# A change to a kernel

A Trainium2 kernel in Tile. Each change is traced through the code before it is run; then its result is given, and at the end why.

## The inputs

From the reference program:

~~~python
kernel_name = 'mk_recurrent_d2_jaxref_r8_5a699d'
~~~

The reference program's inputs, by name, type and shape:

~~~text
L0_attn_x: float32 [1, 1024, 256]
L0_attn_wq: float32 [256, 256]
L0_attn_wk: float32 [256, 64]
L0_attn_wv: float32 [256, 64]
L0_attn_wo: float32 [256, 256]
L0_ffn_gate: float32 [256, 32]
L0_ffn_gate_up_proj: float32 [32, 256, 192]
L0_ffn_down_proj: float32 [32, 96, 256]
L1_attn_W_qkv: float32 [256, 8192]
L1_attn_W_z: float32 [256, 4096]
L1_attn_W_b: float32 [256, 32]
L1_attn_W_a: float32 [256, 32]
L1_attn_conv_w: float32 [8192, 4]
L1_attn_dt_bias: float32 [32]
L1_attn_A_log: float32 [32]
L1_attn_norm_w: float32 [128]
L1_attn_W_out: float32 [4096, 256]
L1_ffn_Wr: float32 [256, 8]
L1_ffn_Wg: float32 [8, 256, 176]
L1_ffn_Wu: float32 [8, 256, 176]
L1_ffn_Wd: float32 [8, 176, 256]
~~~

## The kernel

This version passes the check below. Parts that the changes do not touch are left out, as marked.

~~~python
from contextlib import ExitStack
import concourse.bass as bass
import concourse.tile as tile
from concourse import mybir
from concourse.masks import make_identity
from concourse._compat import with_exitstack
F32 = mybir.dt.float32
FR = mybir.dt.float32r
BF = mybir.dt.bfloat16
AF = mybir.ActivationFunctionType
ALU = mybir.AluOpType
AX = mybir.AxisListType
PSUM = bass.MemoryType.PSUM
# ... lines 14 to 16 left out
T, D = 1024, 256
NT = T // 128
KT = D // 128
def f32(ap):
    return ap.bitcast(F32)
class Ctx:
    pass
# ... lines 24 to 28 left out
def split_weights(nc, pool, tag, shape, loads, bufs=None, raw_bufs=None, eng=None):
    raw = pool.tile(shape, F32, tag=tag + "r", name=tag + "r", bufs=raw_bufs)
    hi = pool.tile(shape, FR, tag=tag + "h", name=tag + "h", bufs=bufs)
    lo = pool.tile(shape, FR, tag=tag + "l", name=tag + "l", bufs=bufs)
    for sel, src in loads:
        nc.sync.dma_start(sel(raw), src)
        nc.gpsimd.dma_start(sel(hi), src)
    (eng or nc.gpsimd).tensor_tensor(lo, raw, f32(hi), ALU.subtract)
    return hi, lo
def rsqrt(nc, c, out, x, n):
    nc.gpsimd.tensor_tensor(out, x, c.mhalf.to_broadcast([128, n]), ALU.pow)
def mm3(nc, out, a, b, start, stop):
    (ah, al), (bh, bl) = a, b
    nc.tensor.matmul(out, al, bh, start=start, stop=False)
    nc.tensor.matmul(out, ah, bh, start=False, stop=False)
    nc.tensor.matmul(out, ah, bl, start=False, stop=stop)
def layer_norm(nc, c, pool, x, xn):
# ... lines 46 to 61 stand in the diff
            sl = slice(512 * h, 512 * h + 512)
            nc.scalar.copy(hi[:, k, sl], p.rearrange("p a b -> p (a b)"))
            nc.vector.tensor_tensor(lo[:, k, sl], p.rearrange("p a b -> p (a b)"), f32(hi[:, k, sl]), ALU.subtract)
def topk_weights(nc, pool, logits, n, k, out, scale):
    e = pool.tile([128, NT, n], F32, tag="e", name="e")
    rest = pool.tile([128, NT, n], F32, tag="rest", name="rest")
    m8 = pool.tile([128, NT, 8], F32, tag="m8", name="m8")
    mx = pool.tile([128, NT], F32, tag="sm", name="mx")
    wide = [128, NT, n]
    nc.vector.tensor_reduce(mx, logits, AX.X, ALU.max)
    nc.vector.tensor_tensor(e, logits, mx[:, :, None].to_broadcast(wide), ALU.subtract)
# ... lines 73 to 75 left out
    nc.vector.tensor_reduce(mx, m8[:, :, 0:k], AX.X, ALU.add)
# ... lines 77 to 80 left out
    nc.vector.tensor_tensor(rest, e, rest, ALU.subtract)
    nc.vector.scalar_tensor_tensor(out, rest, scale, mx[:, :, None].to_broadcast(wide), ALU.mult, ALU.mult)
class Blocks:
    def __init__(self, nc, dram, name, NE, K, per=1):
        self.nc, self.NE, self.K = nc, NE, K
        self.scatters = []
        self.n = -(-(NT * K + NE - 1) // per) * per
        self.xs = dram.tile([self.n * 128 + 128, D], F32, name=name + "xs")
        self.ys = dram.tile([self.n * 128, D], F32, name=name + "ys")
    def clear(self, zero):
        to = self.xs.rearrange("(b p) d -> p b d", p=128)
        self.nc.sync.dma_start(to, zero[:, None, :].to_broadcast([128, self.n + 1, D]))
    def plan(self, keep, pool, p, w):
        nc, NE, K, NB = self.nc, self.NE, self.K, self.n
        I32 = mybir.dt.int32
        def tile(name, shape, dt=F32):
            return pool.tile(shape, dt, tag="pl" + name, name="pl" + name)
        self.wk = keep.tile([128, NT, K], F32, name="wk")
        self.to = keep.tile([128, NT, K], I32, name="to")
        self.of = keep.tile([128, NT, K], I32, name="of")
        self.expert = keep.tile([NB, 1], I32, name="expert")
        before = tile("before", [128, 128], BF)
        nc.gpsimd.memset(before, 1.0)
        nc.gpsimd.affine_select(before, before, [[1, 128]], ALU.is_gt, 0.0, base=0, channel_multiplier=-1)
# ... lines 105 to 122 left out
        while s < NE:
            nxt = tile(f"end{s}", [128, NE])
            nc.vector.tensor_copy(nxt[:, 0:s], end[:, 0:s])
            nc.vector.tensor_tensor(nxt[:, s:NE], end[:, s:NE], end[:, 0 : NE - s], ALU.add)
            end, s = nxt, 2 * s
        first = tile("first", [128, NE])
        nc.vector.tensor_tensor(first, end, nb, ALU.subtract)
        nc.vector.tensor_scalar(first, first, 128.0, 1.0, ALU.mult, ALU.add)
        slot = tile("slot", [128, NT, NE])
        nc.vector.tensor_tensor(slot, loc, base[:, 0:NT], ALU.add)
        nc.vector.tensor_tensor(slot, slot, first[:, None, :].to_broadcast([128, NT, NE]), ALU.add)
# ... lines 134 to 137 left out
        eq = tile("eq", [128, NT, NE])
        for k in range(K):
            nc.vector.tensor_tensor(eq, slot, s8[:, :, k : k + 1].to_broadcast([128, NT, NE]), ALU.is_equal)
            nc.vector.tensor_tensor(eq, eq, w, ALU.mult)
            nc.vector.tensor_reduce(self.wk[:, :, k], eq, AX.X, ALU.add)
        aside = tile("aside", [128, 1], I32)
        asidef = tile("asidef", [128, 1])
        nc.gpsimd.iota(aside, [[0, 1]], base=NB * 128 + 1, channel_multiplier=1)
        nc.vector.tensor_copy(asidef, aside)
        miss = tile("miss", [128, NT, K])
        nc.vector.tensor_scalar(miss, s8[:, :, 0:K], 0.5, None, ALU.is_lt)
        nc.vector.scalar_tensor_tensor(miss, miss, asidef, s8[:, :, 0:K], ALU.mult, ALU.add)
        nc.vector.tensor_scalar(self.to, miss, -1.0, None, ALU.add)
        nc.vector.tensor_scalar(self.of, s8[:, :, 0:K], -1.0, 0.0, ALU.add, ALU.max)
        num = tile("num", [NB, 1], I32)
        numf = tile("numf", [NB, 1])
        nc.gpsimd.iota(num, [[0, 1]], base=0, channel_multiplier=1)
        nc.vector.tensor_copy(numf, num)
        past = tile("past", [NB, NE])
        nc.vector.tensor_scalar(past, end[0:NB], numf, None, ALU.is_le)
        nc.vector.tensor_reduce(numf, past, AX.X, ALU.add)
        nc.vector.tensor_scalar(self.expert, numf, float(NE - 1), None, ALU.min)
    def scatter(self, tc, t, x):
        for k in range(self.K):
            ins = self.nc.gpsimd.indirect_dma_start(out=self.xs[:, :], out_offset=bass.IndirectOffsetOnAxis(ap=self.to[:, t, k : k + 1], axis=0),
                                                    in_=x, in_offset=None).ins
            for other in self.scatters:
                tc.declare_no_dep(ins, other, reason="different rows")
            self.scatters.append(ins)
        return self.scatters[-self.K :]
# ... lines 168 to 180 stand in the diff
    ytok = const.tile([128, NT, D], F32, name="ytok")
    maskm = const.tile([128, 896], BF, name="maskm")
    fo = xn = const.tile([128, NT, D], F32, name="xn")
# ... lines 184 to 192 stand in the diff
    nc.vector.memset(f32(kaug[:, :, :, 24:26]), -1.0)
    nc.vector.memset(vaug, 0.0)
    nc.vector.memset(vaug[:, :, :, 8:9], 1.0)
    with tc.tile_pool(name="l0a", bufs=1) as pa, tc.tile_pool(name="l0ap", bufs=2, space=PSUM) as pp:
        x = pa.tile([128, NT, D], F32, name="x")
        xnh = pa.tile([128, KT, T], FR, name="xnh")
        xnl = pa.tile([128, KT, T], FR, name="xnl")
        zero = pa.tile([128, D], F32, name="zero")
        nc.vector.memset(zero, 0.0)
        nc.sync.dma_start(x, x_d.rearrange("(t p) d -> p t d", p=128))
        NW = NH * HD + 2 * NKV * HD + NE
        loads = []
        off = 0
        for w, n in ((wq, 256), (wk, 64), (wv, 64), (gate, 32)):
            loads.append((lambda t, o=off, n=n: t[:, :, o : o + n], w.rearrange("(k p) n -> p k n", p=128)))
# ... lines 208 to 219 stand in the diff
                ts = slice(t * 128, t * 128 + 128)
                mm3(nc, p, (xnh[:, k, ts], xnl[:, k, ts]), (wh[:, k, :], wl[:, k, :]), k == 0, k == KT - 1)
            nc.scalar.copy(qp[:, t, :], p[:, 0:256])
            nc.scalar.copy(kp[:, t, :], p[:, 256:320])
            nc.scalar.copy(vaug[:, t, :, 0:8], p[:, 320:384].rearrange("p (h d) -> p h d", d=8))
            nc.scalar.copy(logits[:, t, :], p[:, 384:416])
    xr = const.tile([128, NT, D], F32, name="xr")
    nc.sync.dma_start(xr, x_d.rearrange("(t p) d -> p t d", p=128))
    woh = split_weights(nc, const, "wo", [128, KT, D], [(lambda t: t, wo.rearrange("(k p) n -> p k n", p=128))])
    loop = ctx.enter_context(ExitStack())
    pS = loop.enter_context(tc.tile_pool(name="pS", bufs=3, space=PSUM))
    pV = loop.enter_context(tc.tile_pool(name="pV", bufs=1, space=PSUM))
    pF = loop.enter_context(tc.tile_pool(name="pF", bufs=1, space=PSUM))
    fw = loop.enter_context(tc.tile_pool(name="fw", bufs=2))
    fh = loop.enter_context(tc.tile_pool(name="fh", bufs=2))
    at = loop.enter_context(tc.tile_pool(name="at", bufs=2))
    pl = loop.enter_context(tc.tile_pool(name="pl", bufs=1))
    def experts():
        xb, gw, dw, xT, h, hT = [{} for _ in range(6)]
        def load(b):
            xb[b] = fw.tile([128, 2, D], F32, tag="xb", name="xb", bufs=3)
            gw[b] = fw.tile([128, 2, KT, 2 * INTER], F32, tag="gw", name="gw", bufs=3)
            dw[b] = fw.tile([INTER, 2, D], F32, tag="dw", name="dw", bufs=4)
            nc.sync.dma_start(xb[b], moe.xs[256 * b : 256 * b + 256, :].rearrange("(b p) d -> p b d", p=128))
            for i in range(2):
                e = nc.sync.value_load(moe.expert[2 * b + i : 2 * b + i + 1, 0:1], min_val=0, max_val=NE - 1)
                nc.sync.dma_start(gw[b][:, i], gup[bass.ds(e, 1), :, :].rearrange("o (k p) f -> p (o k) f", p=128))
                nc.sync.dma_start(dw[b][:, i], dproj[bass.ds(e, 1), :, :].rearrange("o f d -> f (o d)"))
        def bank(name):
            return pF.tile([128, 2, 256], F32, tag="pf", name=name)
        def turn_x(b):
            p = bank("pxt")
            for i in range(2):
                for k in range(KT):
                    nc.tensor.transpose(p[:, i, 128 * k : 128 * k + 128], xb[b][:, i, 128 * k : 128 * k + 128], c.ident)
            xT[b] = fh.tile([128, 2, KT, 128], F32, tag="xT", name="xT")
            nc.scalar.copy(xT[b].rearrange("p i a b -> p (i a b)"), p.rearrange("p i a -> p (i a)"))
        def up(b):
            p = bank("pg")
            for i in range(2):
                for k in range(KT):
                    nc.tensor.matmul(p[:, i, 0 : 2 * INTER], xT[b][:, i, k, :], gw[b][:, i, k, :], start=(k == 0), stop=(k == KT - 1))
            g, u = p[:, :, 0:INTER], p[:, :, INTER : 2 * INTER]
            h[b] = fh.tile([128, 2, INTER], F32, tag="h", name="h")
# ... lines 264 to 266 left out
        def turn_h(b):
# ... lines 268 to 270 left out
            hT[b] = fh.tile([INTER, 2, 128], F32, tag="hT", name="hT")
# ... lines 272 to 296 left out
                y = fh.tile([128, D], F32, tag="yg", name="yg", bufs=4)
# ... lines 298 to 305 left out
    def tr(dst, src, half=None):
# ... lines 307 to 311 left out
    def row_max(g):
# ... lines 313 to 328 left out
        kz = kzs[g % 2]
# ... lines 330 to 335 left out
        for half in range(2):
            hs = slice(4 * half, 4 * half + 4)
# ... lines 338 to 360 left out
    def attend():
# ... lines 362 to 388 left out
        for g in range(NKV):
            for qb in range(2):
                kz, q2 = ready[g]
# ... lines 392 to 413 left out
        for _ in range(3):
# ... lines 415 to 427 left out
    with tc.manual_schedule(engines={mybir.EngineType.PE, mybir.EngineType.SP}):
# ... lines 429 to 432 left out
        for u in range(steps):
            m = max(0, min(32 * NKV, 32 * (u + 1) // 12 + min(13 + 5 * u, L0MLEAD)) - done)
            done += m
            n = 2 * moe.n
# ... lines 437 to 439 left out
            run("A" + "M" * (m // 2) + "F" * (f // 2) + "A" + "M" * (m - m // 2) + "A" + "F" * (f - f // 2))
        run("MAF" * 60)
    loop.close()
    tail = ctx.enter_context(tc.tile_pool(name="tail", bufs=1))
    pT = ctx.enter_context(tc.tile_pool(name="pT", bufs=2, space=PSUM))
    yh = tail.tile([128, KT, T], FR, name="yh")
    yl = tail.tile([128, KT, T], FR, name="yl")
    transpose_split(nc, c, pT, "pt", ytok, yh, yl)
    for t in range(NT):
        ts = slice(128 * t, 128 * t + 128)
        pf = fo[:, t, :]
        pss = pT.tile([128, D], F32, tag="pss", name="pss")
        for k in range(KT):
            mm3(nc, pss, (yh[:, k, ts], yl[:, k, ts]), (woh[0][:, k, :], woh[1][:, k, :]), k == 0, k == KT - 1)
        th = tail.tile([128, D], F32, tag="gt", name="gt", bufs=2)
        nc.scalar.activation(th, pf, AF.Tanh, scale=0.5)
        nc.vector.scalar_tensor_tensor(th, th, 1.0, pf, ALU.add, ALU.mult)
        nc.vector.scalar_tensor_tensor(th, pss, 0.5, th, ALU.mult, ALU.mult)
        nc.vector.tensor_tensor(x1[:, t, :], xr[:, t, :], th, ALU.add)
        if dbg:
            nc.sync.dma_start(dbg["x1"].rearrange("(t p) d -> p t d", p=128)[:, t, :], x1[:, t, :])
def setup_consts(nc, pool):
    c = Ctx()
    c.ident = pool.tile([128, 128], F32, name="ident")
    make_identity(nc, c.ident)
    c.mhalf = pool.tile([128, 1], F32, name="mhalf")
    nc.vector.memset(c.mhalf, -0.5)
    c.identb = pool.tile([128, 128], BF, name="identb")
    nc.vector.tensor_copy(c.identb, c.ident)
    c.upper = pool.tile([128, 128], BF, name="upper")
    nc.gpsimd.memset(c.upper, 0.0)
    nc.gpsimd.affine_select(c.upper, c.upper, [[1, 128]], ALU.is_ge, -1e30, base=0, channel_multiplier=-1)
    return c
# ... lines 473 to 492 stand in the diff
    NG = NK // 2
    const = ctx.enter_context(tc.tile_pool(name="l1c", bufs=1))
    dram = ctx.enter_context(tc.tile_pool(name="l1d", bufs=1, space=bass.MemoryType.DRAM))
    tiny = ctx.enter_context(tc.tile_pool(name="l1t", bufs=2))
    xnh = const.tile([128, KT, T], FR, name="xnh")
# ... lines 498 to 504 stand in the diff
    nc.gpsimd.memset(f32(tri_l), 1.0)
    nc.gpsimd.affine_select(tri_l, f32(tri_l), [[-1, 128]], ALU.is_gt, 0.0, base=0, channel_multiplier=1)
    cw = const.tile([128, 64, 4], F32, name="cw")
    nc.sync.dma_start(cw, convw.rearrange("(n p) k -> p n k", p=128))
    nw = const.tile([128, 1], F32, name="nw")
    nc.sync.dma_start(nw, normw.rearrange("(p o) -> p o", o=1))
    nc.vector.tensor_scalar(nw, nw, 0.5, None, ALU.mult)
    beta = const.tile([128, NT, NV], F32, name="beta")
    gs = const.tile([128, NT, NG, 2, 4], FR, name="gs")
    eG = const.tile([128, NT, NV], F32, name="eG")
    eR = const.tile([128, NT, NV], F32, name="eR")
    eC = const.tile([128, NT, NV], F32, name="eC")
    wpool = ctx.enter_context(tc.tile_pool(name="w", bufs=2))
    kp = ctx.enter_context(tc.tile_pool(name="k", bufs=1))
    qp = ctx.enter_context(tc.tile_pool(name="q", bufs=1))
    yp = ctx.enter_context(tc.tile_pool(name="y", bufs=1))
    vp = ctx.enter_context(tc.tile_pool(name="v", bufs=NB["v"]))
    pools = {"C": ctx.enter_context(tc.tile_pool(name="pC", bufs=PBUFS["C"], space=PSUM))}
    qss = const.tile([128, NK, NT], F32, name="qss")
    turn = {}
    def ps(name, shape):
        ks = PS[name]
        turn[name] = turn.get(name, -1) + 1
# ... lines 528 to 534 stand in the diff
            table("silu", nc.scalar.activation(d, d, AF.Silu))
    def order_only(ins, before):
        tc.add_manual_dep(ins, before.name, mybir.DependencyInfo(mybir.DependencyClass.NoSync, mybir.DependencyReason.DATA), reason="order")
    last_b = [None]
    def table(kind, ins):
        if not WINDOWS:
            return
        if kind != win[0]:
            win[0], win[1], win[2] = kind, win[2], []
        for before in win[1]:
            order_only(ins.ins, before)
        win[2].append(ins.ins)
    def load_w(src, cols):
        return split_weights(nc, wpool, "w", [128, KT, 256], [(lambda t: t, src[:, cols].rearrange("(k p) n -> p k n", p=128))],
                             bufs=NB["w"], raw_bufs=NB["wr"], eng=nc.vector)
    def project(p, w, j, tsl):
        js = slice(128 * j, 128 * j + 128)
        for k in range(KT):
            mm3(nc, p, (w[0][:, k, js], w[1][:, k, js]), (xnh[:, k, tsl], xnl[:, k, tsl]), k == 0, k == KT - 1)
    lasts = {}
    def conv_half(w, j, n, h, d):
        p = ps("pc", [128, 512])
        project(p, w, j, slice(512 * h, 512 * h + 512))
        if h:
            nc.scalar.activation(d[:, 3:512], p[:, 3:512], AF.Copy, scale=cw[:, n, 3:4])
            nc.vector.scalar_tensor_tensor(d[:, 0:3], p[:, 0:3], cw[:, n, 3:4], lasts.pop(n), ALU.mult, ALU.add)
        else:
            nc.scalar.activation(d, p, AF.Copy, scale=cw[:, n, 3:4])
        for i in (2, 1, 0):
            o = 3 - i
            nc.vector.scalar_tensor_tensor(d[:, o:512], p[:, 0 : 512 - o], cw[:, n, i : i + 1], d[:, o:512], ALU.mult, ALU.add)
        if not h:
            last = lasts[n] = tiny.tile([128, 3], F32, tag="last", name="last", bufs=6)
            nc.vector.tensor_scalar(last, p[:, 509:512], cw[:, n, 0:1], None, ALU.mult)
            for i in (1, 2):
                nc.vector.scalar_tensor_tensor(last[:, 0 : 3 - i], p[:, 509 + i : 512], cw[:, n, i : i + 1], last[:, 0 : 3 - i], ALU.mult, ALU.add)
        silus.append(d)
    class Group:
        pass
    def half(pool, tag, h):
        return pool.tile([128, 512], F32, tag=tag + str(h), name=tag, bufs=NB[tag + str(h)])
    def late_q(g, G):
        w = load_w(wqkv, slice(256 * g, 256 * g + 256))
# ... lines 578 to 590 left out
    def proj_q(g, G):
# ... lines 592 to 599 left out
    def proj_v(g, G):
# ... lines 601 to 605 left out
        for j in range(2):
            w = nxt
            G.v.append([vp.tile([128, 2, 512], F32, tag="v", name="v") for _ in range(2)])
# ... lines 609 to 625 left out
    def pre(g, G):
# ... lines 627 to 629 left out
        hs = slice(4 * g, 4 * g + 4)
# ... lines 631 to 650 left out
    def solve(g, G):
# ... lines 652 to 654 left out
        Adt = bt.tile([128, 2048], F32, tag="b0", name="Ad")
        Ad = Adt[:, 0:1024].rearrange("p (a b) -> p a b", b=32)
        Ab = bt.tile([128, 32, 32], F32, tag="b1", name="Ab")
        X = bt.tile([128, 32, 32], F32, tag="b2", name="X")
# ... lines 659 to 673 left out
        Un = bt.tile([128, 32, 64], F32, tag="b0", name="Un")
        Ut = bt.tile([128, 32, 32], F32, tag="b1", name="Ut")
# ... lines 676 to 681 left out
    def inverse(g, G):
        P = bt.tile([128, 32, 32], F32, tag="b2", name="P")
# ... lines 684 to 725 left out
    def recs(g, G):
        G.S = [None, None]
        G.oss = rc.tile([128, 2, 2, NT], F32, tag="oss", name="oss")
        hs = slice(4 * g, 4 * g + 4)
        st = {}
        def chan(cc):
            return cc // 4, slice(128 * (cc % 4), 128 * (cc % 4) + 128)
        def scores(cc):
            hf, ch = chan(cc)
# ... lines 735 to 739 left out
        def turn(cc, j):
            hf, ch = chan(cc)
# ... lines 742 to 746 left out
            kd = rc.tile([128, 2, 128], F32, tag="kd", name="kd", bufs=NB["kd"])
            bv = rc.tile([128, 2, 128], F32, tag="bv", name="bv", bufs=NB["bv"])
# ... lines 749 to 754 left out
        def state(cc, j):
            hf, ch = chan(cc)
            h0 = 4 * g + 2 * j
            v = G.v[j][hf][:, :, ch]
            kd, bv = st[cc, j]
# ... lines 760 to 770 left out
        def delta(cc, j):
            kd, bv = st[cc, j]
# ... lines 773 to 778 left out
        def update(cc, j):
            hf, ch = chan(cc)
            h0 = 4 * g + 2 * j
            kd, W = st.pop((cc, j))
# ... lines 783 to 789 left out
            if cc + 1 < NT:
                S2 = rc.tile([128, 2, 128], F32, tag="S", name="S", bufs=NB["S"])
                with tc.high_priority(offset=RPRIO):
                    if cc:
                        nc.gpsimd.tensor_tensor(S2, G.S[j], eC[:, cc, h0 : h0 + 2, None].to_broadcast([128, 2, 128]), ALU.mult)
                        nc.vector.tensor_tensor(S2, S2, pS, ALU.add)
                    else:
                        nc.vector.tensor_copy(S2, pS)
                G.S[j] = S2
            o = G.v[j][hf][:, :, ch]
            if cc:
                nc.vector.tensor_tensor(o, o, pm, ALU.add)
            else:
                nc.vector.tensor_copy(o, pm)
            for i in range(2):
                sq = rc.tile([128, 128], BF, tag="sq", name="sq")
# ... lines 806 to 829 left out
            if more:
                turn(cc + 1, 1)
                yield
    def outp(g, G):
        def load(j):
            h0 = 4 * g + 2 * j
            return load_w(wz, slice(128 * h0, 128 * h0 + 256)), split_weights(nc, wpool, "w", [128, 2, D], [
                (lambda t: t, wout[128 * h0 : 128 * h0 + 256, :].rearrange("(i p) d -> p i d", p=128))], bufs=NB["w"], raw_bufs=NB["wr"], eng=nc.vector)
# ... lines 838 to 843 stand in the diff
            rs = rc.tile([128, 2, 2, n], F32, tag="rs", name="rs")
            qe = rc.tile([128, 2, n], F32, tag="qe", name="qe")
            nc.vector.tensor_scalar(qe, qss[:, 2 * g : 2 * g + 2, c0:c1], 1.28e-4, 1.28e-10, ALU.mult, ALU.add)
            for j in range(2):
                nc.vector.scalar_tensor_tensor(rs[:, j], G.oss[:, j, :, c0:c1], 1.0 / 128, qe[:, j, None, :].to_broadcast([128, 2, n]),
                                               ALU.mult, ALU.add)
            rf = rs.rearrange("p j a b -> p (j a b)")
            rsqrt(nc, c, rf, rf, 4 * n)
            for j in range(2):
                for hf in range(c0 // 4, c1 // 4):
                    i = units.index((j, hf))
# ... lines 855 to 858 left out
                    yield from out_half(g, G, j, hf, rs[:, j, :, 4 * hf - c0 : 4 * hf - c0 + 4], *ws)
            yield from pend.pop()()
    def out_half(g, G, j, hf, rs, wzj, woj):
        tsl = slice(512 * hf, 512 * hf + 512)
        gzs = []
        for i in range(2):
            o = G.v[j][hf][:, i, :].rearrange("p (c d) -> p c d", d=128)
            nc.gpsimd.tensor_tensor(o, o, rs[:, i, :, None].to_broadcast([128, 4, 128]), ALU.mult)
            p = ps("pz", [128, 512])
            project(p, wzj, i, tsl)
            gz = yp.tile([128, 512], F32, tag="gz", name="gz", bufs=NB["gz"])
            nc.scalar.activation(gz, p, AF.Tanh, scale=0.5)
            nc.vector.scalar_tensor_tensor(gz, gz, 1.0, p, ALU.add, ALU.mult)
            gzs.append((o, gz))
            yield
        if pend:
            yield from pend.pop()()
        yh = yp.tile([128, 2, 512], FR, tag="yh", name="yh", bufs=NB["yh"])
        yl = yp.tile([128, 2, 512], FR, tag="yl", name="yl", bufs=NB["yl"])
        for i, (o, gz) in enumerate(gzs):
            pt = ps("pto", [128, 4, 128])
            for q in range(4):
                nc.tensor.transpose(pt[:, q, :], o[:, q, :], c.ident)
            nc.vector.scalar_tensor_tensor(gz, gz, nw, pt.rearrange("p a b -> p (a b)"), ALU.mult, ALU.mult)
            nc.scalar.copy(yh[:, i, :], gz)
            nc.gpsimd.tensor_tensor(yl[:, i, :], gz, f32(yh[:, i, :]), ALU.subtract)
            yield
# ... lines 886 to 892 stand in the diff
            for i in range(2):
                nc.tensor.matmul(p, wol[:, i, dsl], yh[:, i, :], start=(i == 0), stop=False)
# ... lines 895 to 903 stand in the diff
        else:
            nc.gpsimd.dma_start(dst, st, accum_op=ALU.add)
# ... lines 906 to 925 stand in the diff
                nc.sync.dma_start(gw[b][:, :, i, :], w[bass.ds(e, 1), :, :].rearrange("o (k p) f -> p (o k) f", p=128))
            nc.sync.dma_start(dw[b], wd[bass.ds(e, 1), :, :].rearrange("o (k p) d -> p (o k) d", p=HF))
        def turn_x(b):
# ... lines 929 to 938 stand in the diff
                nc.tensor.matmul(p[:, 0 : 2 * INTER], xT[b][:, k, :], gw[b][:, k].rearrange("p g f -> p (g f)"), start=(k == 0), stop=(k == KT - 1))
            g, u = p[:, 0:INTER], p[:, INTER : 2 * INTER]
            nc.scalar.activation(h[b], g, AF.Tanh, scale=0.5)
            nc.vector.scalar_tensor_tensor(h[b], h[b], 1.0, g, ALU.add, ALU.mult)
            nc.vector.tensor_tensor(h[b], h[b], u, ALU.mult)
        def turn_h(b):
# ... lines 945 to 959 stand in the diff
                turn_x(b)
            yield
            if b > b0:
                turn_h(b - 1)
            yield
            if b < b1:
                up(b)
            yield
            if b > b0:
                down(b - 1)
            if b + 1 < b1:
                load(b + 1)
            yield
    Gs = [Group() for _ in range(NG)]
    for G in Gs:
        G.d = {}
    def all_groups(unit, *lists):
        for g in range(NG):
            yield from unit(g, Gs[g])
    def flush():
# ... lines 980 to 987 stand in the diff
            items += [(a + (b - a) * (i + 0.5) / n, s) for i in range(n)]
        for _, s in sorted(items, key=lambda x: x[0]):
            with tc.high_priority(offset=XPRIO if s == "X" else 0):
                next(streams[s], None)
    with tc.tile_pool(name="l1a", bufs=1) as pa, tc.tile_pool(name="l1ap", bufs=2, space=PSUM) as pp:
        tri_u = pa.tile([128, 128], F32, name="tri_u")
        nc.gpsimd.memset(tri_u, 1.0)
        nc.gpsimd.affine_select(tri_u, tri_u, [[1, 128]], ALU.is_ge, 0.0, base=0, channel_multiplier=-1)
# ... lines 996 to 1004 stand in the diff
        t0 = pa.tile([128, NT, NV], F32, name="t0")
        t1 = pa.tile([128, NT, NV], F32, name="t1")
        t2 = pa.tile([128, NT, NV], F32, name="t2")
        dt = pa.tile([128, NV], F32, name="dt")
        ea = pa.tile([128, NV], F32, name="ea")
# ... lines 1010 to 1019 stand in the diff
        for _ in range(5):
            next(streams["K"])
        next(streams["U"])
        with tc.high_priority(offset=GPRIO):
            for h in range(2):
                p = pp.tile([128, 4, 72], F32, tag="pq", name="pq")
                for i in range(4):
                    ts = slice(128 * (4 * h + i), 128 * (4 * h + i) + 128)
                    for k in range(KT):
                        mm3(nc, p[:, i, :], (xnh[:, k, ts], xnl[:, k, ts]), (wh[:, k, :], wl[:, k, :]), k == 0, k == KT - 1)
                nc.scalar.copy(ba[:, 4 * h : 4 * h + 4, :], p)
            nc.vector.tensor_scalar(beta, ba[:, :, 0:32], -87.0, None, ALU.max)
            nc.scalar.activation(beta, beta, AF.Exp, scale=-1.0)
            nc.vector.tensor_scalar(beta, beta, 1.0, None, ALU.add)
            nc.vector.reciprocal(beta, beta)
            nc.vector.tensor_tensor(t0, ba[:, :, 32:64], dt[:, None, :].to_broadcast([128, NT, NV]), ALU.add)
            nc.vector.scalar_tensor_tensor(t1, t0, -1.0, t0, ALU.mult, ALU.min)
            nc.scalar.activation(t1, t1, AF.Exp)
            nc.vector.tensor_scalar(t2, t1, 2.0, None, ALU.add)
# ... lines 1039 to 1042 left out
            for n in (17, 15, 13, 11, 9, 7, 5, 3):
                nc.vector.scalar_tensor_tensor(g, g, 2.0 / n, t2, ALU.add, ALU.mult)
            nc.vector.scalar_tensor_tensor(g, g, 2.0, t1, ALU.add, ALU.mult)
            nc.vector.scalar_tensor_tensor(g, t0, 0.0, g, ALU.max, ALU.add)
            nc.vector.scalar_tensor_tensor(g, g, -1.0, ea[:, None, :].to_broadcast([128, NT, NV]), ALU.mult, ALU.mult)
# ... lines 1048 to 1050 left out
            nc.gpsimd.tensor_tensor(gs[:, :, :, 1, :], g4, f32(gs[:, :, :, 0, :]), ALU.subtract)
# ... lines 1052 to 1055 left out
        topk_weights(nc, pa, ba[:, :, 64:72], NE, 2, chosen, 0.5)
        moe.plan(const, pa, pp.tile([128, 2, NT * NE], F32, tag="pq", name="plan"), chosen)
    x1_done()
    mp = ctx.enter_context(tc.tile_pool(name="m", bufs=NB["m"]))
    bt = ctx.enter_context(tc.tile_pool(name="bt", bufs=NB["bt"]))
    rc = ctx.enter_context(tc.tile_pool(name="rc", bufs=2))
    for k in "RB":
        pools[k] = ctx.enter_context(tc.tile_pool(name="p" + k, bufs=PBUFS[k], space=PSUM))
    def scatters():
        for t in range(NT):
            xt = rc.tile([128, D], F32, tag="kd", name="xt", bufs=NB["kd"])
            nc.sync.dma_start(xt, xnd[128 * t : 128 * t + 128, :])
            for ins in moe.scatter(tc, t, xt):
                order_only(ins, last_b[0].ins)
            yield
    streams["S"] = scatters()
# ... lines 1072 to 1104 stand in the diff
    x, wq, wk, wv, wo, gate, gup, dproj,
    wqkv, wz, wb, wa, convw, dtb, alog, normw, wout, wr, wg, wu, wd,
    out,
):
    nc = tc.nc
    c = setup_consts(nc, ctx.enter_context(tc.tile_pool(name="cst", bufs=1)))
# ... lines 1111 to 1120 stand in the diff
        "L1_ffn_Wd"]
_OUTS = [((1, 1024, 256), "float32")]
def kernel(**inputs):
    import numpy as _np
    import concourse.bacc as _bacc
    import concourse.tile as _tile
    from concourse import mybir as _mybir
    from concourse.bass_utils import run_bass_kernel_spmd as _run
    nc = _bacc.Bacc("TRN2", target_bir_lowering=False, num_devices=1)
    arrays, args = {}, []
    for name in _INS:
        a = _np.ascontiguousarray(inputs[name])
        arrays[f"in_{name}_dram"] = a
        args.append(nc.dram_tensor(f"in_{name}_dram", a.shape, _mybir.dt.from_np(a.dtype), kind="ExternalInput").ap())
    for i, (shape, dtype) in enumerate(_OUTS):
        dt = _mybir.dt.from_np(_np.dtype(dtype))
        args.append(nc.dram_tensor(f"out_{i}_dram", shape, dt, kind="ExternalOutput").ap())
# ... lines 1138 to 1140 left out
    got = tuple(r.results[0][f"out_{i}_dram"] for i in range(len(_OUTS)))
    return got[0]
~~~

## The check

Each version is built for the chip and then run in the instruction-level simulator with its race detector on. The run must end, and the outputs must be finite and agree with the reference within bounds. A version can fail by a data race, a semaphore race, a deadlock, NaN or inf, wrong values, a read of memory that it has not written, or a refusal by the build. The simulator fills memory that was never written with NaN and refuses most reads of bytes that still belong to an earlier tile. Tile gives a tile its slot at its first write; tiles of one tag take their slots in the order in which the code first writes them, while other ready work may be reordered; a deadlock over slots is found when the kernel is built.

## Change 1, to the kernel above

~~~diff
--- before.py
+++ after.py
@@ -46,16 +46,19 @@
     st = pool.tile([128, NT, 6], F32, tag="lnst", name="lnst")
     mv = pool.tile([128, NT, 2], F32, tag="lnmv", name="lnmv")
     rs = pool.tile([128, NT], F32, tag="lnrs", name="lnrs")
-    for t in range(NT):
-        nc.vector.bn_stats(st[:, t, :], x[:, t, :])
-        nc.vector.bn_aggr(mv[:, t, :], st[:, t, :])
-    nc.vector.tensor_scalar(rs, mv[:, :, 1], 1e-5, None, ALU.add)
-    rsqrt(nc, c, rs, rs, NT)
-    for t in range(NT):
-        nc.vector.tensor_scalar(xn[:, t, :], x[:, t, :], mv[:, t, 0:1], rs[:, t : t + 1], ALU.subtract, ALU.mult)
+    H = NT // 2
+    for h in range(2):
+        hs = slice(H * h, H * h + H)
+        for t in range(H * h, H * h + H):
+            nc.vector.bn_stats(st[:, t, :], x[:, t, :])
+            nc.vector.bn_aggr(mv[:, t, :], st[:, t, :])
+        nc.vector.tensor_scalar(rs[:, hs], mv[:, hs, 1], 1e-5, None, ALU.add)
+        rsqrt(nc, c, rs[:, hs], rs[:, hs], H)
+        for t in range(H * h, H * h + H):
+            nc.vector.tensor_scalar(xn[:, t, :], x[:, t, :], mv[:, t, 0:1], rs[:, t : t + 1], ALU.subtract, ALU.mult)
 def transpose_split(nc, c, ps, tag, xn, hi, lo):
-    for k in range(KT):
-        for h in range(2):
+    for h in range(2):
+        for k in range(KT):
             p = ps.tile([128, 4, 128], F32, tag=tag, name="ptr")
             for j in range(4):
                 nc.tensor.transpose(p[:, j, :], xn[:, 4 * h + j, k * 128 : (k + 1) * 128], c.ident)
@@ -168,13 +171,16 @@
     def gather(self, t, k, y):
         self.nc.gpsimd.indirect_dma_start(out=y, out_offset=None, in_=self.ys[:, :],
                                           in_offset=bass.IndirectOffsetOnAxis(ap=self.of[:, t, k : k + 1], axis=0))
-def l0_block(ctx, tc, c, x_d, wq, wk, wv, wo, gate, gup, dproj, x1, dbg=None):
+def l0_block(ctx, tc, c, x_d, wq, wk, wv, wo, gate, gup, dproj, x1, moe1, dbg=None):
     nc = tc.nc
     NH, NKV, HD = 32, 8, 8
     INTER, NE = 96, 32
     SC = 1.0 / (HD ** 0.5)
     const = ctx.enter_context(tc.tile_pool(name="l0c", bufs=1))
     small = ctx.enter_context(tc.tile_pool(name="l0s", bufs=2))
+    kzs = [const.tile([128, 4, T], FR, tag=f"kz{i}", name=f"kz{i}") for i in range(2)]
+    qaugs = [const.tile([128, NT, 4, 32], FR, tag=f"qaug{i}", name=f"qaug{i}") for i in range(2)]
+    kaug = const.tile([128, NT, 4, 32], FR, tag="kaug", name="kaug")
     qp = const.tile([128, NT, 256], F32, name="qp")
     kp = const.tile([128, NT, 64], F32, name="kp")
     vaug = const.tile([128, NT, NKV, 32], F32, name="vaug")
@@ -184,9 +190,6 @@
     logits = const.tile([128, NT, NE], F32, name="logits")
     dram = ctx.enter_context(tc.tile_pool(name="l0d", bufs=1, space=bass.MemoryType.DRAM))
     moe = Blocks(nc, dram, "l0", NE, 4, per=2)
-    qaugs = [const.tile([128, NT, 4, 32], FR, tag=f"qaug{i}", name=f"qaug{i}") for i in range(2)]
-    kaug = const.tile([128, NT, 4, 32], FR, tag="kaug", name="kaug")
-    kzs = [const.tile([128, 4, T], FR, tag=f"kz{i}", name=f"kz{i}") for i in range(2)]
     for q in qaugs:
         nc.vector.memset(f32(q), 0.0)
     nc.vector.memset(f32(kaug), 0.0)
@@ -208,12 +211,14 @@
             off += n
         wh, wl = split_weights(nc, pa, "wqkv", [128, KT, NW], loads)
         for kz in kzs:
-            nc.gpsimd.memset(f32(kz), 0.0)
+            for h in range(4):
+                nc.scalar.copy(kz[:, h, :].rearrange("p (a b) -> p a b", b=D), zero[:, None, :].to_broadcast([128, T // D, D]))
         layer_norm(nc, c, small, x, xn)
         transpose_split(nc, c, pp, "ptr", xn, xnh, xnl)
         nc.gpsimd.memset(maskm, 0.0)
         nc.gpsimd.affine_select(maskm, maskm, [[-1, 896]], ALU.is_ge, -1e30, base=384, channel_multiplier=1)
         moe.clear(zero)
+        moe1.clear(zero)
         for t in range(NT):
             p = pp.tile([128, NW], F32, tag="pq", name="pq")
             for k in range(KT):
@@ -473,20 +478,21 @@
 PBUFS = {'C': 3, 'R': 3, 'B': 2}
 PS = {'pc': 'C', 'pxt': 'C', 'pg': 'C', 'pht': 'C', 'pe': 'B', 'pkk': 'B', 'pm': 'B', 'pm2': 'B', 'pm3': 'B', 'pkq': 'R', 'pt': 'R', 'pk': 'R', 'pw': 'R', 'ps': 'R', 'pz': 'C', 'pto': 'C', 'pout': 'C', 'pd': 'C', 'pfs': 'R'}
 WINDOWS = True
-FSEG = (12, 11)
+FSEG = (10, 13)
 NB = {'k0': 4, 'k1': 4, 'q0': 2, 'q1': 3, 'v': 8, 'm': 4, 'b': 3, 'd': 14, 'yh': 1, 'yl': 1, 'gz': 2, 'w': 3, 'S': 3, 'kd': 3, 'bv': 3, 'wr': 1, 'st': 1, 'bt': 1}
 GPRIO = 2000
 RPRIO = 300
 XPRIO = 150
-START = (("P", 8, 0, 0.3), ("S", 8, 0.3, 0.31), ("V", 9, 0, 0.45), ("Q", 5, 0.15, 0.5), ("U", 1, 0.52, 0.52), ("X", 32, 0.3, 0.5), ("I", 6, 0.7, 1),
-         ("F", 52, 0.35, 1), ("K", 1, 0.85, 0.85), ("K", 2, 0.9, 0.97), ("U", 1, 0.98, 0.98))
+START = (("P", 8, 0, 0.3), ("X", 32, 0.3, 0.5), ("V", 9, 0.3, 0.62), ("Q", 5, 0.6, 0.75), ("U", 1, 0.76, 0.76), ("I", 6, 0.78, 0.95),
+         ("K", 1, 0.85, 0.85), ("K", 2, 0.9, 0.97), ("U", 1, 0.98, 0.98))
 STEP = (("R", 72, 0, 1), ("K", 2, 0, 0.03), ("L", 1, 0.04, 0.04), ("U", 1, 0.085, 0.085), ("O", 1, 0.05, 0.05), ("O", 22, 0.12, 0.6),
         ("O", 2, 0.61, 0.67), ("P", 4, 0, 0.1), ("P", 3, 0.1, 0.2), ("P", 1, 0.28, 0.28), ("X", 32, 0.28, 0.4), ("V", 1, 0.3, 0.3),
         ("V", 4, 0.4, 0.6), ("Q", 1, 0.47, 0.47), ("V", 4, 0.69, 0.85), ("Q", 3, 0.55, 0.72), ("I", 6, 0.02, 0.26), ("I", 6, 0.76, 0.99),
         ("K", 1, 0.78, 0.78), ("K", 2, 0.86, 0.9), ("U", 1, 0.92, 0.92), ("L", 1, 0.93, 0.93))
-LAST = (("R", 72, 0, 1), ("I", 6, 0.02, 0.3), ("L", 1, 0, 0.06), ("U", 1, 0.08, 0.08), ("O", 1, 0.02, 0.02), ("O", 22, 0.04, 0.45),
-        ("O", 2, 0.48, 0.54), ("O", 1, 0.5, 0.5), ("O", 12, 0.57, 1), ("F", 48, 0.3, 1.2), ("O", 12, 1, 1.4))
-def l1_block(ctx, tc, c, x1, wqkv, wz, wb, wa, convw, dtb, alog, normw, wout, wr, wg, wu, wd, out, x1_done=lambda: None):
+LAST = (("R", 72, 0, 1), ("I", 6, 0.02, 0.26), ("L", 1, 0.04, 0.04), ("U", 1, 0.085, 0.085), ("O", 1, 0.05, 0.05), ("O", 22, 0.1, 0.46), ("O", 2, 0.47, 0.51), ("O", 1, 0.52, 0.52), ("O", 12, 0.6, 0.88),
+        ("F", 56, 0.05, 0.7), ("E", 1, 0.75, 0.75), ("O", 2, 0.93, 0.96), ("E", 4, 0.97, 1.03), ("O", 10, 1.1, 1.4), ("E", 4, 1.5, 1.6))
+STEP0 = tuple(x for x in STEP if x[0] != "O" and (x[0] != "L" or x[2] > 0.5)) + (("S", 8, 0.02, 0.29), ("F", 44, 0.42, 0.72))
+def l1_block(ctx, tc, c, x1, moe, wba, wqkv, wz, wb, wa, convw, dtb, alog, normw, wout, wr, wg, wu, wd, out, x1_done=lambda: None):
     nc = tc.nc
     NV, NK = 32, 16
     NE, INTER = 8, 176
@@ -498,7 +504,6 @@
     xnl = const.tile([128, KT, T], FR, name="xnl")
     x1d = dram.tile([T, D], F32, name="x1d")
     xnd = dram.tile([T, D], F32, name="xnd")
-    moe = Blocks(nc, dram, "l1", NE, 2)
     sTd = dram.tile([2, 2, 128, 512], F32, name="sTd")
     nc.sync.dma_start(x1d.rearrange("(t p) d -> p t d", p=128), x1)
     tri_l = const.tile([128, 128], FR, name="tri_l")
@@ -528,7 +533,7 @@
         k = ks[turn[name] % len(ks)]
         return pools[k].tile(shape, F32, tag="p" + k, name=name)
     win = [None, [], []]
-    silus, pend = [], []
+    silus, pend, sT = [], [], {}
     def do_silus():
         while silus:
             d = silus.pop(0)
@@ -838,6 +843,10 @@
         parts = [(0, 4), (4, 8)] if g == NG - 1 else [(0, 8)]
         units = [(j, hf) for c0, c1 in parts for j in range(2) for hf in range(c0 // 4, c1 // 4)]
         nxt = load(0)
+        if g == NG - 1:
+            for hf in range(2):
+                sT[hf] = vp.tile([128, 2, 512], F32, tag="v", name="sT")
+                nc.sync.dma_start(sT[hf], sTd[hf].rearrange("d p t -> p d t"))
         yield
         for c0, c1 in parts:
             n = c1 - c0
@@ -886,7 +895,8 @@
         pend.append(lambda: project_out(g, j, hf, yh, yl, woj))
     def project_out(g, j, hf, yh, yl, woj):
         woh, wol = woj
-        st = yp.tile([128, 2, 512], F32, tag="st", name="st", bufs=NB["st"])
+        if g < NG - 1:
+            st = yp.tile([128, 2, 512], F32, tag="st", name="st", bufs=NB["st"])
         for dd in range(2):
             dsl = slice(128 * dd, 128 * dd + 128)
             p = ps("pout", [128, 512])
@@ -895,9 +905,15 @@
                 nc.tensor.matmul(p, woh[:, i, dsl], yh[:, i, :], start=False, stop=False)
             for i in range(2):
                 nc.tensor.matmul(p, woh[:, i, dsl], yl[:, i, :], start=False, stop=(i == 1))
-            nc.scalar.copy(st[:, dd, :], p)
+            if g == NG - 1:
+                nc.vector.tensor_tensor(sT[hf][:, dd, :], sT[hf][:, dd, :], p, ALU.add)
+            else:
+                nc.scalar.copy(st[:, dd, :], p)
             if not dd:
                 yield
+        if g == NG - 1:
+            yield
+            return
         dst = sTd[hf].rearrange("d p t -> p d t")
         if 2 * g + j == 0:
             nc.gpsimd.dma_start(dst, st)
@@ -906,20 +922,44 @@
         yield
     def ffn():
         b0 = 0
-        for cnt in FSEG:
-            yield from ffn_blocks(b0, b0 + cnt)
+        for i, cnt in enumerate(FSEG):
+            yield from ffn_blocks(b0, b0 + cnt, (in_outputs, in_inverses)[i]())
             b0 += cnt
-    def ffn_blocks(b0, b1):
-        HF = INTER // 2
+    HF = INTER // 2
+    class Place:
+        pass
+    def in_outputs():
+        out = []
+        st = yp.tile([128, 1024], F32, tag="st", name="fst", bufs=NB["st"])
+        for i, tag in enumerate(("yh", "yl")):
+            y = yp.tile([128, 1024], F32, tag=tag, name="f" + tag, bufs=NB[tag])
+            gz = yp.tile([128, 512], F32, tag="gz", name="fgz", bufs=NB["gz"])
+            w = wpool.tile([128, 512], F32, tag=("wh", "wl")[i], name="fw" + str(i), bufs=NB["w"])
+            q = Place()
+            q.gw, q.xT = y[:, 0 : 4 * INTER], y[:, 4 * INTER : 4 * INTER + 256]
+            q.h, q.hT = st[:, INTER * i : INTER * i + INTER], st[:, 512 + 256 * i : 768 + 256 * i]
+            q.xb, q.y, q.dw = gz[:, 0:256], gz[:, 256:512], w
+            out.append(q)
+        return out
+    def in_inverses():
+        out = []
         hold = mp.tile([128, 2, 1024], F32, tag="m", name="fin")
         work = mp.tile([128, 2, 1024], F32, tag="m", name="fwork")
         dws = vp.tile([128, 2, 512], F32, tag="v", name="fdw")
+        for i in range(2):
+            q = Place()
+            q.xb, q.gw, q.dw = hold[:, i, 0:256], hold[:, i, 256 : 256 + 4 * INTER], dws[:, i, :]
+            q.xT, q.h = work[:, i, 0:256], work[:, i, 256 : 256 + INTER]
+            q.hT, q.y = work[:, i, 512:768], work[:, i, 768:1024]
+            out.append(q)
+        return out
+    def ffn_blocks(b0, b1, place):
         xb, gw, dw, xT, h, hT = [{} for _ in range(6)]
         def load(b):
-            i = b % 2
-            xb[b] = hold[:, i, 0:256]
-            gw[b] = hold[:, i, 256 : 256 + 4 * INTER].rearrange("p (k g f) -> p k g f", k=KT, g=2)
-            dw[b] = dws[0:HF, i, :].rearrange("p (k d) -> p k d", k=2)
+            q = place[b % 2]
+            xb[b] = q.xb
+            gw[b] = q.gw.rearrange("p (k g f) -> p k g f", k=KT, g=2)
+            dw[b] = q.dw[0:HF].rearrange("p (k d) -> p k d", k=2)
             nc.sync.dma_start(xb[b], moe.xs[128 * b : 128 * b + 128, :])
             e = nc.sync.value_load(moe.expert[b : b + 1, 0:1], min_val=0, max_val=NE - 1)
             for i, w in enumerate((wg, wu)):
@@ -929,10 +969,10 @@
             p = ps("pxt", [128, 512])
             for k in range(KT):
                 nc.tensor.transpose(p[:, 128 * k : 128 * k + 128], xb[b][:, 128 * k : 128 * k + 128], c.ident)
-            wk = work[:, b % 2]
-            xT[b] = wk[:, 0:256].rearrange("p (k t) -> p k t", k=KT)
-            h[b] = wk[:, 256 : 256 + INTER]
-            nc.scalar.copy(wk[:, 0:256], p[:, 0:256])
+            q = place[b % 2]
+            xT[b] = q.xT.rearrange("p (k t) -> p k t", k=KT)
+            h[b] = q.h
+            nc.scalar.copy(q.xT, p[:, 0:256])
         def up(b):
             p = ps("pg", [128, 512])
             for k in range(KT):
@@ -945,15 +985,16 @@
             p = ps("pht", [128, 512])
             for k in range(2):
                 nc.tensor.transpose(p[0:HF, 128 * k : 128 * k + 128], h[b][:, HF * k : HF * k + HF], c.ident)
-            hT[b] = work[:, b % 2, 512:1024]
-            nc.scalar.copy(hT[b][0:HF, 0:256], p[0:HF, 0:256])
+            hT[b] = place[b % 2].hT
+            nc.scalar.copy(hT[b][0:HF], p[0:HF, 0:256])
         def down(b):
             hy = hT[b]
             p = ps("pd", [128, 512])
             for k in range(2):
                 nc.tensor.matmul(p[:, 0:D], hy[0:HF, 128 * k : 128 * k + 128], dw[b][:, k, :], start=(k == 0), stop=(k == 1))
-            nc.scalar.copy(hy[:, 256:512], p[:, 0:D])
-            nc.sync.dma_start(moe.ys[128 * b : 128 * b + 128, :], hy[:, 256:512])
+            y = place[b % 2].y
+            nc.scalar.copy(y, p[:, 0:D])
+            nc.sync.dma_start(moe.ys[128 * b : 128 * b + 128, :], y)
         load(b0)
         for b in range(b0, b1 + 1):
             if b < b1:
@@ -980,8 +1021,34 @@
         while True:
             do_silus()
             yield
+    def ending():
+        fo = [half(kp, "k", i % 2) for i in range(4)]
+        xr = [rc.tile([128, 512], F32, tag="d", name="xr", bufs=NB["d"]) for _ in range(4)]
+        def of(tiles, t):
+            return tiles[t // 2][:, 256 * (t % 2) : 256 * (t % 2) + 256]
+        for t in range(NT):
+            nc.sync.dma_start(of(xr, t), x1d[128 * t : 128 * t + 128, :])
+        for t in range(NT):
+            y = rc.tile([128, 512], F32, tag="d", name="yg", bufs=NB["d"])
+            for k in range(2):
+                moe.gather(t, k, y[:, 256 * k : 256 * k + 256])
+            nc.scalar.activation(of(fo, t), y[:, 0:256], AF.Copy, scale=moe.wk[:, t, 0:1])
+            nc.vector.scalar_tensor_tensor(of(fo, t), y[:, 256:512], moe.wk[:, t, 1:2], of(fo, t), ALU.mult, ALU.add)
+        for i in range(4):
+            nc.scalar.activation(fo[i], fo[i], AF.Silu)
+        yield
+        for t in range(NT):
+            ts = slice(128 * (t % 4), 128 * (t % 4) + 128)
+            pf = ps("pfs", [128, D])
+            for dd in range(2):
+                nc.tensor.transpose(pf[:, 128 * dd : 128 * dd + 128], sT[t // 4][:, dd, ts], c.ident)
+            th = of(fo, t)
+            nc.vector.tensor_tensor(th, th, pf, ALU.mult)
+            nc.vector.tensor_tensor(th, th, of(xr, t), ALU.add)
+            nc.sync.dma_start(out[128 * t : 128 * t + 128, :], th)
+            yield
     streams = {"K": all_groups(proj_k), "L": (x for g in range(1, NG) for x in late_q(g, Gs[g])), "P": all_groups(pre), "X": all_groups(solve), "I": all_groups(inverse), "V": all_groups(proj_v),
-               "Q": all_groups(proj_q), "R": all_groups(recs), "O": all_groups(outp), "F": ffn(), "U": flush()}
+               "Q": all_groups(proj_q), "R": all_groups(recs), "O": all_groups(outp), "F": ffn(), "U": flush(), "E": ending()}
     def weave(*lists):
         items = []
         for s, n, a, b in lists:
@@ -996,9 +1063,6 @@
         chosen = pa.tile([128, NT, NE], F32, name="chosen")
         ones = pa.tile([128, 128], F32, name="ones")
         nc.vector.memset(ones, 1.0)
-        zero = pa.tile([128, D], F32, name="zero")
-        nc.vector.memset(zero, 0.0)
-        moe.clear(zero)
         xn = pa.tile([128, NT, D], F32, name="xn")
         ba = pa.tile([128, NT, 72], F32, name="ba")
         g = pa.tile([128, NT, NV], F32, name="g")
@@ -1010,10 +1074,7 @@
         nc.sync.dma_start(dt, dtb.rearrange("(o n) -> o n", o=1).to_broadcast([128, NV]))
         nc.sync.dma_start(ea, alog.rearrange("(o n) -> o n", o=1).to_broadcast([128, NV]))
         nc.scalar.activation(ea, ea, AF.Exp)
-        loads = []
-        for off, (w, n) in zip((0, 32, 64), ((wb, 32), (wa, 32), (wr, 8))):
-            loads.append((lambda t, o=off, n=n: t[:, :, o : o + n], w.rearrange("(k p) n -> p k n", p=128)))
-        wh, wl = split_weights(nc, pa, "wba", [128, KT, 72], loads)
+        wh, wl = wba
         layer_norm(nc, c, tiny, x1, xn)
         nc.sync.dma_start(xnd.rearrange("(t p) d -> p t d", p=128), xn)
         transpose_split(nc, c, pp, "ptr", xn, xnh, xnl)
@@ -1072,33 +1133,7 @@
     with tc.manual_schedule(engines={mybir.EngineType.PE}):
         weave(*START)
         for g in range(NG):
-            weave(*(LAST if g == NG - 1 else [x for x in STEP if g or x[0] != "O" and (x[0] != "L" or x[2] > 0.5)]))
-    fo = mp.tile([128, NT, D], F32, tag="m", name="fo")
-    for t in range(NT):
-        for k in range(2):
-            tag = ("kd", "bv")[k]
-            y = rc.tile([128, D], F32, tag=tag, name="yg", bufs=NB[tag])
-            moe.gather(t, k, y)
-            if k:
-                nc.vector.scalar_tensor_tensor(fo[:, t, :], y, moe.wk[:, t, k : k + 1], fo[:, t, :], ALU.mult, ALU.add)
-            else:
-                nc.scalar.activation(fo[:, t, :], y, AF.Copy, scale=moe.wk[:, t, 0:1])
-    sT = mp.tile([128, 2, T], F32, tag="m", name="sT")
-    for hf in range(2):
-        nc.sync.dma_start(sT[:, :, 512 * hf : 512 * hf + 512], sTd[hf].rearrange("d p t -> p d t"))
-    for t in range(NT):
-        ts = slice(128 * t, 128 * t + 128)
-        xr = rc.tile([128, D], F32, tag="kd", name="xr", bufs=NB["kd"])
-        th = rc.tile([128, D], F32, tag="bv", name="th2", bufs=NB["bv"])
-        nc.sync.dma_start(xr, x1d[ts, :])
-        pf = ps("pfs", [128, D])
-        for dd in range(2):
-            dsl = slice(128 * dd, 128 * dd + 128)
-            nc.tensor.transpose(pf[:, dsl], sT[:, dd, ts], c.ident)
-        nc.scalar.activation(th, fo[:, t, :], AF.Silu)
-        nc.vector.tensor_tensor(th, th, pf, ALU.mult)
-        nc.vector.tensor_tensor(th, th, xr, ALU.add)
-        nc.sync.dma_start(out[ts, :], th)
+            weave(*(LAST if g == NG - 1 else STEP if g else STEP0))
 @with_exitstack
 def tile_recurrent(
     ctx, tc,
@@ -1111,10 +1146,15 @@
     with ExitStack() as hold:
         xp = hold.enter_context(tc.tile_pool(name="xp", bufs=1, side="right"))
         x1 = xp.tile([128, NT, D], F32, name="x1")
+        moe1 = Blocks(nc, ctx.enter_context(tc.tile_pool(name="x1d", bufs=1, space=bass.MemoryType.DRAM)), "l1", 8, 2)
+        loads = []
+        for off, (w, n) in zip((0, 32, 64), ((wb, 32), (wa, 32), (wr, 8))):
+            loads.append((lambda t, o=off, n=n: t[:, :, o : o + n], w.rearrange("(k p) n -> p k n", p=128)))
+        wba = split_weights(nc, xp, "wba", [128, KT, 72], loads)
         with ExitStack() as s:
-            l0_block(s, tc, c, x[0], wq, wk, wv, wo, gate, gup, dproj, x1)
+            l0_block(s, tc, c, x[0], wq, wk, wv, wo, gate, gup, dproj, x1, moe1)
         with ExitStack() as s:
-            l1_block(s, tc, c, x1, wqkv, wz, wb, wa, convw, dtb, alog, normw, wout, wr, wg, wu, wd, out[0], hold.close)
+            l1_block(s, tc, c, x1, moe1, wba, wqkv, wz, wb, wa, convw, dtb, alog, normw, wout, wr, wg, wu, wd, out[0], hold.close)
 _INS = ["L0_attn_x", "L0_attn_wq", "L0_attn_wk", "L0_attn_wv", "L0_attn_wo", "L0_ffn_gate", "L0_ffn_gate_up_proj",
         "L0_ffn_down_proj", "L1_attn_W_qkv", "L1_attn_W_z", "L1_attn_W_b", "L1_attn_W_a", "L1_attn_conv_w",
         "L1_attn_dt_bias", "L1_attn_A_log", "L1_attn_norm_w", "L1_attn_W_out", "L1_ffn_Wr", "L1_ffn_Wg", "L1_ffn_Wu",
~~~

### Trace

1. Hunks in order.
 - `layer_norm` runs in two halves, and `transpose_split` swaps its loops.
 - `l0_block` moves `kzs`, `qaugs` and `kaug`; `kz` is zeroed by ScalarE copies of `zero`; `moe1.clear(zero)` is added.
 - `FSEG`, `START` and `LAST` change; `STEP0` is new.
 - `moe` and `wba` arrive in `l1_block` as arguments.
 - `sT` becomes two tiles of tag `v`, and `project_out` adds into them for the last group.
 - The ffn takes its memory from `in_outputs` (tags `st`, `yh`, `yl`, `gz`, `wh`, `wl`) or `in_inverses` (tags `m`, `v`).
 - `ending` replaces the serial tail, with tags `k0`, `k1`, `d` and PSUM `pfs`.
 - `tile_recurrent` builds `moe1` and `wba`.

2. Layer norm. With H = 4, half 0 fills `mv` and `rs` for t = 0..3 before their use, and half 1 does t = 4..7. In `transpose_split`, h = 0 reads `xn` tokens 0..3 only. All eight tokens are written, and (k, h) still covers four 512-wide pieces. This closes.

3. Zeroing `kz`. `kz[:, h, :]` has 1024 columns, split 4 by 256; `zero[:, None, :]` is broadcast to [128, 4, 256]. The shapes match, h runs 0..3, and `nc.vector.memset(zero, 0.0)` is earlier. SBUF to SBUF on ScalarE is legal.

4. `moe1` and `wba`. Is every row of `xs` cleared? n = ceil((16+7)/1) = 23, and `clear` covers n+1 = 24 blocks, including the aside rows. `wba` sits in `xp`, closed by `hold.close` through `x1_done()`, after the `mm3` that reads `wh`, `wl`. The call passes `x1, moe1, wba, wqkv`, matching the signature. Closed.

5. Stream counts for F. Each block index gives four yields. Segment 0: b = 0..10, 44 yields; `STEP0` has 44. Segment 1: b = 10..23, 56 yields; `LAST` has 56. 10 + 13 = 23 blocks. The scatter units at 0.02..0.29 precede F at 0.42, so `xs` is scattered before `load(0)` in code order.

6. `in_outputs` ranges. `y[:, 0:704]` and `y[:, 704:960]` fit in 1024; `st` uses 0..352 and 512..1024; `gz` uses 0..256 and 256..512; `w` is 512 wide, cut to 88 partitions. No two places overlap. Step 0 has no O units, so `st`, `yh`, `yl` and `gz` are otherwise idle. `fw0` and `fw1` take one slot each of `wh` and `wl`, leaving two. The four V units sit at 0.425..0.575 and the first of the later Q units at 0.578, so a V weight can be freed before Q multiplies. The loads inside `proj_v` are left out; nothing printed contradicts this.

7. Stream counts for O. `outp` yields once after its load. Each of four units yields 2 + 2, and each of four `project_out` calls yields 2: 1 + 16 + 8 = 25. `STEP` has 1 + 22 + 2 = 25, and `STEP0` has none, so step g handles group g-1. Steps 1..6 consume groups 0..5, and the first 25 O items of `LAST` are group 6. The remaining 1 + 12 + 2 + 10 = 25 are group 7.

8. Slots of tag `v`. `NB["v"]` is 8. `G.v.append([vp.tile(...) for _ in range(2)])` runs for j = 0, 1, so four tiles per group. START makes group 0's, and step g makes group g+1's (V items 1 + 4 + 4). On entry to `LAST`, group 7's four were written in step 6. Group 6's four are still read by `o = G.v[j][hf][:, i, :]` in `out_half`. All eight slots are held.

9. What does `in_inverses` need at the start of `LAST`? It asks `dws = vp.tile([128, 2, 512], F32, tag="v", name="fdw")`, first written by `nc.sync.dma_start(dw[b], ...)` in `load(10)`. That is a ninth live tile of tag `v`, so the DMA must wait until one of group 6's tiles is released.

10. Positions of F in `LAST`: ("F", 56, 0.05, 0.7), item k at 0.05 + 0.011607(k + 0.5).
 - k = 0 (0.0558): `load(10)`, `turn_x(10)`.
 - k = 2 (0.0790): `up(10)`.
 - k = 3 (0.0906): `load(11)`.
 - k = 4, 5, 6: `turn_x(11)`, `turn_h(10)`, `up(11)`.
 - k = 7 (0.1371): `down(10)`, whose matmul reads `dw[b][:, k, :]`, which is `dws`.

11. Positions of O in `LAST`: one at 0.05, then 22 at 0.1 + 0.016364(i + 0.5).
 - 0.05: `load(0)`.
 - 0.1082 and 0.1245: the two `pz` projections of unit (0, 0).
 - 0.1409: transposes of `o` for i = 0.
 - 0.1573: transposes of `o` for i = 1, the last read of group 6's `v[0][0]`.
 The other three tiles belong to later units. The earliest release is therefore at 0.1573. A hidden yield in the left-out lines of `outp` could only make it later.

12. Does TensorE order bind these? `with tc.manual_schedule(engines={mybir.EngineType.PE}):` encloses the weave, so TensorE instructions stay in written order. The Trainium skill's TensorE page also has matmuls start and complete in program order. `down(10)` at 0.1371 waits for the `dw` DMA; the DMA waits for a `v` slot; the slot waits for TensorE transposes at 0.1573; those stand behind `down(10)`. The cycle closes.

13. Can a slot come from elsewhere? Group 7's tiles are read by its own O units, after 0.52. Group 5's slots went to group 7. Priority settings on other engines do not move TensorE. The old `LAST` placed F from 0.3 and unit (0, 0)'s last transpose at 0.04 + 0.41*3.5/22 = 0.105, so its `dws` had a slot in time. Nothing frees one in the new order.

14. Remaining places. `hold` and `work` take two `m` slots at 0.0558, where in other steps the next group's matrices are made; the lines that fix `m` are left out. The two `sT` tiles come at 0.52, after group 6's last O item near 0.5, so their slots are free and `sTd` holds groups 0..6. `ending` gathers at 0.75, after F at 0.7. The adds into `sT` have one PSUM input each, which is legal for VectorE.

15. Weighing. The only fault found is the wait cycle over tag `v` in `LAST`: `dws` needs a ninth slot, and its reader is written on TensorE before the transposes that free one. It does not depend on timing, and it is found when the kernel is built, before any value is computed. The forecast is a deadlock.

Verdict before the run: it deadlocks (chance of passing: 6 in 100).

### Result

The version deadlocked.

~~~text
DeadlockException: Deadlock detected!
Tile fdw_18466 (needed by I-18479, InstDMACopy from kernel.py::967) is waiting for a slot of tag 'v' of pool 'v' (bufs=8); all of that tag's slots are held by v_15968, v_15969, v_16338, v_16339, v_17624, v_17625, v_17994, v_17995.
Tile wr_19398 (needed by I-19401, InstDMACopy from kernel.py::34) is waiting for a slot of tag 'wr' (without tag= or offset=, a tile's tag is its name) of pool 'w' (bufs=1); all of that tag's slots are held by wr_18741.
Tile wh_18742 (needed by I-18745, InstDMACopy from kernel.py::35) is waiting for a slot of tag 'wh' (without tag= or offset=, a tile's tag is its name) of pool 'w' (bufs=3); all of that tag's slots are held by wh_18453, wh_18459, wh_18736.
If the tiles on a line above must be live at the same time, raise bufs= for their tag or give some of them another tag.
  line 1178, in kernel: with _tile.TileContext(nc, schedule_with_timeline_sim=True) as tc:
~~~

## Trying a fix

Step 12 found this cycle: `fdw_18466` is the ninth live tile of tag 'v' (bufs=8), behind the eight listed group tiles. The `wr` and `wh` lines are loads queued behind the same stop. The repair must place `load(10)` after the first release. Separately, the two O units at 0.93 likely read `G.oss` before the last R units write it.

~~~diff
--- before.py
+++ after.py
@@ -491,5 +491,5 @@
         ("K", 1, 0.78, 0.78), ("K", 2, 0.86, 0.9), ("U", 1, 0.92, 0.92), ("L", 1, 0.93, 0.93))
 LAST = (("R", 72, 0, 1), ("I", 6, 0.02, 0.26), ("L", 1, 0.04, 0.04), ("U", 1, 0.085, 0.085), ("O", 1, 0.05, 0.05), ("O", 22, 0.1, 0.46), ("O", 2, 0.47, 0.51), ("O", 1, 0.52, 0.52), ("O", 12, 0.6, 0.88),
-        ("F", 56, 0.05, 0.7), ("E", 1, 0.75, 0.75), ("O", 2, 0.93, 0.96), ("E", 4, 0.97, 1.03), ("O", 10, 1.1, 1.4), ("E", 4, 1.5, 1.6))
+        ("F", 56, 0.2, 0.7), ("E", 1, 0.75, 0.75), ("E", 4, 0.97, 1.03), ("O", 2, 1.03, 1.06), ("O", 10, 1.1, 1.4), ("E", 4, 1.5, 1.6))
 STEP0 = tuple(x for x in STEP if x[0] != "O" and (x[0] != "L" or x[2] > 0.5)) + (("S", 8, 0.02, 0.29), ("F", 44, 0.42, 0.72))
 def l1_block(ctx, tc, c, x1, moe, wba, wqkv, wz, wb, wa, convw, dtb, alog, normw, wout, wr, wg, wu, wd, out, x1_done=lambda: None):
~~~

`load(10)` now comes at 0.204 and `down(10)` at 0.267, both after the transposes at 0.157 that release a `v` slot. F still ends before the gathers at 0.75, and 56 units remain. The O total stays 50; its second part now starts after R ends, so `rs` sees all of `G.oss`. The two `sT` tiles still find slots at 0.52. The remaining risk is a fault in `ending` over tags `k0`, `k1` or `d`, whose other users are partly left out. Chance of passing: 80 in 100.

The patched version passed the check.

The pass confirms that the slot cycle is cured: `down(10)` now follows the release, and no edge is added. "The repair must place `load(10)` after the first release" is too strong: `q.dw` could take another tag, and with tag `v` kept it is the TensorE reader `down(10)` that has to be written after the freeing transposes, while the DMA of `load(10)` may wait for its slot. F gives up its early start at 0.05. The O hunk rests on a guess at the left-out `G.oss` writers, and no run tested it alone; the patched version was not run on a chip.

## Why change 1 failed

What decides it is that a tile waits for a slot until the last use of the tile holding it, and that `tc.manual_schedule(engines={mybir.EngineType.PE})` keeps TensorE in written order. The first rule shows in the message, the second in the code. A borrowed tile's TensorE reader therefore has to be written after the TensorE work on which the freeing of its slot depends, here the transposes of `o`. Before the change, `LAST` started F at 0.3, after that transpose at 0.105.

On a chip. The build stops while the instructions are being ordered, so no program exists and nothing reaches a chip.

The trace in hindsight. Steps 8 to 12 decided it, and they hold when recounted, as do the 44 and 56 F yields and the 25 O yields. The trace never set the two O items of `LAST` at 0.93..0.96 against the R items. The first of them, at 0.9375, computes `rs` from `G.oss` for chunks 4 to 7, while R's last item is at 71.5/72 = 0.993. The lines that write `oss` are left out and no run tested the old place alone, so this stays open.

Step 14's remark on tag `m` and step 6's on the loads inside `proj_v` rested on left-out lines. The pass of the patched version, which keeps `hold`, `work` and `in_outputs`, settles both for the check. It does so for `hold` and `work` at F's later start. Step 11's caution about a hidden yield is answered by the 25 O items.

To carry over. When work is moved earlier in a hand-ordered TensorE weave, count the live tiles of each tag it borrows at its new position. Then check that all TensorE work on which the freeing of a slot depends is written before the first TensorE instruction that needs the borrowed tile.
